# A change to a kernel

A Trainium2 kernel in raw Bass for eight cores. Each change is traced through the code before it is run; then its result is given, and at the end why.

## The inputs

From the reference program:

~~~python
kernel_name = 'mk_macaron_d1_jaxref_1024_4acb8f'
def setup_inputs(seed: int = 0):
    np.random.seed(seed)
    _w = jnp.asarray
    def _L0_attn_setup():
        import jax, jax.numpy as jnp
        import numpy as np
        N_HEADS = 16
        key = jax.random.key(seed)
        k1, k2 = jax.random.split(key)
        B, N, D = (2, 2048, 1024)
        hidden_states = jax.random.normal(k1, (B, N, D), dtype=jnp.float32)
        std = 0.02 / np.sqrt(2.0 * 24 * D)
        queries_weight = jax.random.normal(k2, (D, D), dtype=jnp.float32) * std
        return {'hidden_states': hidden_states, 'queries_weight': queries_weight}
    _L0_attn_in = _L0_attn_setup()
    def _L0_ffn_setup():
        import jax, jax.numpy as jnp
        import numpy as np
        B, N, D = (4, 2048, 1024)
        SPARSITY = 0.01
        key = jax.random.key(seed)
        k1, k2, k3 = jax.random.split(key, 3)
        x = jax.random.normal(k1, (B, N, D), dtype=jnp.float32)
        spatial = jax.random.normal(k2, (D, D), dtype=jnp.float32) * 0.02
        freq = jnp.fft.fft(spatial, axis=-1)
        k = int(D * SPARSITY)
        mag = jnp.abs(freq)
        kth = jax.lax.top_k(mag, k)[0][:, -1:]
        w_sparse = jnp.where(mag >= kth, freq, 0.0 + 0j)
        bias = jax.random.normal(k3, (D,), dtype=jnp.float32) * 0.01
        return {'x': x, 'w_freq_real': jnp.real(w_sparse).astype(jnp.float32), 'w_freq_imag': jnp.imag(w_sparse).astype(jnp.float32), 'bias': bias}
    _L0_ffn_in = _L0_ffn_setup()
    _d = {
        "L0_attn_hidden_states": _L0_attn_in["hidden_states"],
        "L0_attn_queries_weight": _L0_attn_in["queries_weight"],
        "L0_ffn_w_freq_real": _L0_ffn_in["w_freq_real"],
        "L0_ffn_w_freq_imag": _L0_ffn_in["w_freq_imag"],
        "L0_ffn_bias": _L0_ffn_in["bias"],
    }
    _x0 = _d["L0_attn_hidden_states"]
    _d["L0_attn_hidden_states"] = jax.random.normal(jax.random.fold_in(jax.random.key(seed), 1), (8, 4096, 1024), dtype=_x0.dtype)
    del _x0
    return _d
~~~

## The kernel

This version passes the check below. Parts that the changes do not touch are left out, as marked.

~~~python
import contextlib
import numpy as np
import concourse.bass as bass
import concourse.mybir as mybir
from concourse.bass_utils import run_bass_kernel_spmd
F32 = mybir.dt.float32
F16 = mybir.dt.float16
F32R = mybir.dt.float32r
BF16 = mybir.dt.bfloat16
AF = mybir.ActivationFunctionType
ALU = mybir.AluOpType
AX = mybir.AxisListType
D = 1024
T = 4096
NG = T // 128
NP = NG // 2
NH = 16
EPS = 1e-5
SPL = 128.0
SPH = 80.0
WS = 256.0
QK = 1.0 / 512.0
VS = 8.0
VA = (1.0 - 1.0 / (VS * VS)) ** 0.5
TINY = 1e-36
TS = 4096.0
NSLOT = 6
RING = [(1, 0), (1, 1)]
# ... lines 29 to 32 left out
RPOS = {item: i + 2 for i, item in enumerate(RING)}
BANKS = [0, 1, 4, 5, 2, 3, 6, 7]
GSLOT = {(0, 0): 0, (1, 0): 512, (1, 1): 1024, (0, 1): 1536}
def build_program():
    nc = bass.Bass("TRN2", target_bir_lowering=False)
    d_x = nc.dram_tensor("x", [T, D], F32, kind="ExternalInput")
    d_wq = nc.dram_tensor("wq", [D, D], F32, kind="ExternalInput")
    d_wra = nc.dram_tensor("wra", [512, D], F32, kind="ExternalInput")
    d_wrb = nc.dram_tensor("wrb", [512, D], F32, kind="ExternalInput")
    d_wia = nc.dram_tensor("wia", [512, D], F32, kind="ExternalInput")
    d_wib = nc.dram_tensor("wib", [512, D], F32, kind="ExternalInput")
    d_row0 = nc.dram_tensor("row0", [1, 2 * D], F32, kind="ExternalInput")
    d_bias = nc.dram_tensor("bias", [D], F32, kind="ExternalInput")
    d_tab = nc.dram_tensor("tab", [D, 1024], F16, kind="ExternalInput")
    d_mask = nc.dram_tensor("mask128", [128, 128], F32, kind="ExternalInput")
    d_id = nc.dram_tensor("ident", [128, 128], F32, kind="ExternalInput")
    d_out = nc.dram_tensor("out", [T, D], F32, kind="ExternalOutput")
    with contextlib.ExitStack() as S0:
        E0 = S0.enter_context
        with contextlib.ExitStack() as S2:
            ps_all = S2.enter_context(nc.psum_tensor("ps_all", [128, 4096], F32))
        ps_T = E0(nc.psum_tensor("ps_T", [128, 1024], F32))
        ps_A = [E0(nc.psum_tensor("ps_A0", [128, 1024], F32)),
                E0(nc.psum_tensor("ps_A1", [128, 1024], F32))]
        ps_S = E0(nc.psum_tensor("ps_S", [128, 512], F32))
        ps_B = E0(nc.psum_tensor("ps_B", [128, 512], F32))
        def sem(name):
            return E0(nc.semaphore(name))
# ... lines 61 to 98 left out
        m_mv = {k: sem("m_mv%d" % k) for k in (1, 2, 3)}
        m_ve = {k: sem("m_ve%d" % k) for k in (1, 2, 3)}
        m_rs = {k: sem("m_rs%d" % k) for k in (1, 2, 3)}
        m_n = {k: sem("m_n%d" % k) for k in (1, 2, 3)}
        m_b = {k: sem("m_b%d" % k) for k in (1, 3)}
        m_t = {k: sem("m_t%d" % k) for k in (1, 2, 3)}
        m_pu = {k: sem("m_pu%d" % k) for k in (1, 2, 3)}
# ... lines 106 to 125 left out
        s_ones = E0(nc.sbuf_tensor("s_ones", [128, 128], F32))
        smask = E0(nc.sbuf_tensor("smask", [128, 128], F32))
        sid = E0(nc.sbuf_tensor("sid", [128, 128], F32))
        gq = E0(nc.sbuf_tensor("gq", [128, 16], F32))
        sexp = E0(nc.sbuf_tensor("sexp", [128, 2], F32))
        snv = E0(nc.sbuf_tensor("snv", [128, 2], F32))
        scal = E0(nc.sbuf_tensor("scal", [128, 12], F32))
        bnst = {k: [E0(nc.sbuf_tensor("bnst%d%d" % (k, j), [128, 12], F32)) for j in range(2)]
                for k in (1, 2, 3)}
        mv = {k: [E0(nc.sbuf_tensor("mv%d%d" % (k, j), [128, 4], F32)) for j in range(2)]
              for k in (1, 2, 3)}
        rstd = {k: [E0(nc.sbuf_tensor("rstd%d%d" % (k, j), [128, 2], F32)) for j in range(2)]
                for k in (1, 2, 3)}
        with contextlib.ExitStack() as S1:
            E1 = S1.enter_context
            tst = E1(nc.sbuf_tensor("tst", [128, 8192], F16))
            fold = E1(nc.sbuf_tensor("fold", [128, 2048], F32))
            gf = E1(nc.sbuf_tensor("gf", [128, 2048], F32))
            tU = E1(nc.sbuf_tensor("tU", [128, 4096], F32R))
            tV = E1(nc.sbuf_tensor("tV", [128, 4096], F32R))
            gX = E1(nc.sbuf_tensor("gX", [128, 8192], F32R))
            gY = E1(nc.sbuf_tensor("gY", [128, 8192], F32R))
            with contextlib.ExitStack() as S4:
                row0 = S4.enter_context(nc.sbuf_tensor("row0_sb", [1, 2048], F32))
            uX = [E1(nc.sbuf_tensor("uX0", [128, 4096], F32R))]
            uY = [E1(nc.sbuf_tensor("uY0", [128, 4096], F32R))]
            with contextlib.ExitStack() as S4:
                E4 = S4.enter_context
                wst = [E4(nc.sbuf_tensor("wst0", [128, 4096], F32)),
                       E4(nc.sbuf_tensor("wst1", [128, 4096], F32))]
            uX.append(E1(nc.sbuf_tensor("uX1", [128, 4096], F32R)))
            uY.append(E1(nc.sbuf_tensor("uY1", [128, 4096], F32R)))
            junk = E1(nc.sbuf_tensor("junk", [128, 2048], F32))
        nA = [E0(nc.sbuf_tensor("nA%d" % j, [128, 1024], F32)) for j in range(2)]
        R = [E0(nc.sbuf_tensor("R%d" % j, [128, 1024], F32)) for j in range(2)]
        with contextlib.ExitStack() as S1:
            wqA = S1.enter_context(nc.sbuf_tensor("wqA", [128, 4096], F32))
        R += [E0(nc.sbuf_tensor("R%d" % j, [128, 1024], F32)) for j in range(2, NSLOT)]
        with contextlib.ExitStack() as S1:
            wqB = S1.enter_context(nc.sbuf_tensor("wqB", [128, 4096], F32))
        qU = E0(nc.sbuf_tensor("qU", [128, 2048], F16))
        qV = E0(nc.sbuf_tensor("qV", [128, 2048], F16))
        E0(nc.sbuf_tensor("pad5", [128, 1024], F32))
        qX = E0(nc.sbuf_tensor("qX", [128, 2048], F16))
        qY = E0(nc.sbuf_tensor("qY", [128, 2048], F16))
        sX = [E0(nc.sbuf_tensor("sX%d" % j, [128, 2048], F16)) for j in range(2)]
        sY = [E0(nc.sbuf_tensor("sY0", [128, 2048], F16))]
        with contextlib.ExitStack() as S1:
            vc = S1.enter_context(nc.sbuf_tensor("vc", [128, 1024], F32))
        sY.append(E0(nc.sbuf_tensor("sY1", [128, 2048], F16)))
        wMX = E0(nc.sbuf_tensor("wMX", [128, 8192], F16))
        with contextlib.ExitStack() as S1:
            vt = S1.enter_context(nc.sbuf_tensor("vt", [128, 2048], F32))
        vU = [E0(nc.sbuf_tensor("vU%d" % j, [128, 1024], F16)) for j in range(2)]
        vV = [E0(nc.sbuf_tensor("vV%d" % j, [128, 1024], F16)) for j in range(2)]
        sU = [E0(nc.sbuf_tensor("sU0", [128, 1024], F16))]
        sV = [E0(nc.sbuf_tensor("sV0", [128, 1024], F16))]
        wMY = E0(nc.sbuf_tensor("wMY", [128, 8192], F16))
        with contextlib.ExitStack() as S1:
            mst = [S1.enter_context(nc.sbuf_tensor("mst%d" % j, [128, 2048], F32))
                   for j in range(2)]
        sM = [E0(nc.sbuf_tensor("sM%d" % j, [128, 1024], F32)) for j in range(2)]
        n2 = [E0(nc.sbuf_tensor("n2%d" % j, [128, 1024], F32)) for j in range(2)]
        wQX = E0(nc.sbuf_tensor("wQX", [128, 8192], F16))
        sU.append(E0(nc.sbuf_tensor("sU1", [128, 1024], F16)))
        sV.append(E0(nc.sbuf_tensor("sV1", [128, 1024], F16)))
        E0(nc.sbuf_tensor("pad2", [128, 3072], F32))
        wQY = E0(nc.sbuf_tensor("wQY", [128, 8192], F16))
        pU = [E0(nc.sbuf_tensor("pU%d" % j, [128, 1024], F16)) for j in range(2)]
        E0(nc.sbuf_tensor("pad3", [128, 1024], F32))
        pV = [E0(nc.sbuf_tensor("pV%d" % j, [128, 1024], F16)) for j in range(2)]
        E0(nc.sbuf_tensor("pad4", [128, 1024], F32))
        pU.append(E0(nc.sbuf_tensor("pU2", [128, 1024], F16)))
        pV.append(E0(nc.sbuf_tensor("pV2", [128, 1024], F16)))
        sqj = E0(nc.sbuf_tensor("sqj", [128, 1024], F32))
        sbias = E0(nc.sbuf_tensor("sbias", [128, 1024], F32))
        block = E0(nc.Block())
        def tile128(buf, ob, j):
            return buf[:, 1024 * ob + 128 * j:1024 * ob + 128 * (j + 1)]
        def qbank(P, half):
            return 1 - half if P == NP - 1 else half
        def bank(i):
            return ps_all[:, 512 * i:512 * (i + 1)]
        def wqsrc(j):
            return (wqB if j < 4 else wqA)[:, 1024 * (j % 4):1024 * (j % 4 + 1)]
        def sc_(m, i):
            return scal[:, 6 * m + i:6 * m + i + 1]
        def sy_load(sy, g):
            sy.dma_start(R[g % NSLOT][:, :], d_x[128 * g:128 * (g + 1), :]
                         ).then_inc(m_dx[g % NSLOT], 16)
        @block.sync
        def _(sy):
            for t in range(4):
                if t >= 2:
                    sy.wait_ge(m_fold, 2 * (t - 1))
                for n, src_ in enumerate((d_wra, d_wrb, d_wia, d_wib)):
                    sy.dma_start(wst[t % 2][:, 1024 * n:1024 * (n + 1)],
                                 src_[128 * t:128 * (t + 1), :]
                                 ).then_inc((m_dwr if n < 2 else m_dwi)[t % 2], 16)
                if t == 0:
                    sy.dma_start(row0[:, :], d_row0.ap()).then_inc(m_drow, 16)
                sy.dma_start(tst[:, 2048 * t:2048 * (t + 1)].rearrange("p (n a) -> p n a", a=1024),
                             d_tab[256 * t:256 * (t + 1), :].rearrange("(n p) a -> p n a", p=128)
                             ).then_inc(m_dtab[t], 16)
            sy.dma_start(smask[:, :], d_mask.ap()).then_inc(m_dsm, 16)
            sy.dma_start(sid[:, :], d_id.ap()).then_inc(m_dsm, 16)
            sy.dma_start(sbias[:, :], d_bias.ap().unsqueeze(0).broadcast_to([128, D])
                         ).then_inc(m_dbias, 16)
            sy.wait_ge(m_tu, 4)
            sy.wait_ge(m_tv, 4)
            for g in range(2):
                sy_load(sy, g)
            sy.wait_ge(m_gx, 8)
            sy.wait_ge(m_gy, 8)
            sy.wait_ge(m_gq, 4)
            for h in range(2):
                for j in range(4):
                    if h:
                        sy.wait_ge(m_qq, j + 1)
                    r0 = 512 * h + 128 * j
                    sy.dma_start(wqA[:, 1024 * j:1024 * (j + 1)], d_wq[r0:r0 + 128, :]
                                 ).then_inc(m_dq[h], 16)
            sy.wait_ge(m_v, 4)
            for j in range(4):
                sy.dma_start(wqB[:, 1024 * j:1024 * (j + 1)], d_wq[128 * j:128 * (j + 1), :]
                             ).then_inc(m_dq[2], 16)
            sy.wait_ge(m_qx, 4)
            sy.wait_ge(m_qy, 4)
            for g in range(2, NSLOT):
                sy_load(sy, g)
            for g in range(NG - 1):
                sy.wait_ge(m_e[3], g + 1)
                sy.dma_start(d_out[128 * g:128 * (g + 1), :], R[g % NSLOT][:, :]
                             ).then_inc(m_do[g % NSLOT], 16)
                if g + NSLOT < NG:
                    sy.wait_ge(m_do[g % NSLOT], 16 * (g // NSLOT + 1))
                    sy_load(sy, g + NSLOT)
            for h in range(2):
                sy.wait_ge(m_eh, h + 1)
                sy.dma_start(d_out[128 * (NG - 1):T, 512 * h:512 * (h + 1)],
                             R[(NG - 1) % NSLOT][:, 512 * h:512 * (h + 1)]
                             ).then_inc(m_doh, 16)
            for s in range(NSLOT):
                sy.wait_ge(m_do[s], 16 * len(range(s, NG - 1, NSLOT)))
            sy.wait_ge(m_doh, 32)
            sy.wait_ge(m_dsm, 32)
            sy.wait_ge(m_dbias, 16)
        def gp_scales(gp, m, undo):
# ... lines 274 to 280 left out
            gp.tensor_scalar(sc_(m, 2), sc_(m, 0), WS * (SPH - 1.0), None,
                             op0=ALU.mult).then_inc(m_sc[m], 1)
            gp.tensor_scalar(sc_(m, 3), sc_(m, 0), WS * SPH, None,
                             op0=ALU.mult).then_inc(m_sc[m], 1)
            gp.tensor_scalar(sc_(m, 4), sc_(m, 1), undo / WS, None,
                             op0=ALU.mult).then_inc(m_sc[m], 1)
        def gp_rstd(gp, k, g):
            gp.wait_ge(m_mv[k], g + 1)
            if g >= 2:
                gp.wait_ge(m_n[k], g - 1)
            r2 = rstd[k][g % 2]
            if k == 1:
                gp.tensor_scalar(r2[:, 0:1], mv[k][g % 2][:, 1:2], EPS, None,
                                 op0=ALU.add).then_inc(m_ve[k], 1)
            else:
                vs2 = VS * VS if k == 2 else 1.0
                gp.tensor_scalar(r2[:, 0:1], mv[k][g % 2][:, 3:4], 1.0 / D / vs2, EPS / vs2,
                                 op0=ALU.mult, op1=ALU.add).then_inc(m_ve[k], 1)
            gp.wait_ge(m_ve[k], g + 1)
            gp.tensor_tensor(r2[:, 1:2], r2[:, 0:1], sexp[:, 0:1], op=ALU.pow).then_inc(m_rs[k], 1)
        def gp_bias(gp, k, g):
            r = R[g % NSLOT]
            gp.wait_ge(m_n[k], g + 1)
            gp.tensor_tensor(r[:, :], r[:, :], sbias[:, :], op=ALU.add).then_inc(m_b[k], 1)
        @block.gpsimd
        def _(gp):
            gp.memset(s_ones[:, :], 1.0).then_inc(m_ones, 1)
            gp.memset(sexp[:, 0:1], -0.5).then_inc(m_exp, 1)
            gp.memset(sexp[:, 1:2], 0.5).then_inc(m_exp, 1)
            gp.wait_ge(m_exp, 2)
            gp_rstd(gp, 1, 0)
            gp_rstd(gp, 1, 1)
            gp_scales(gp, 0, 0.5)
            gp.wait_ge(m_bh, 1)
            gp.wait_ge(m_my, 2)
            gp_bias(gp, 1, 0)
            gp.wait_ge(m_my, 4)
            gp_bias(gp, 1, 1)
            gp_scales(gp, 1, 1.0 / QK)
            gp.wait_ge(m_v, 4)
            for j in range(2):
                gp.memset(sU[j][:, :], 0.0).then_inc(m_sz, 1)
                gp.memset(sV[j][:, :], 0.0).then_inc(m_sz, 1)
            gp_rstd(gp, 2, 0)
            for P in range(NP):
                a, b, a1, b1, a2, b2 = [2 * P - 2 + i for i in range(6)]
                gp_rstd(gp, 2, b1)
                if P < NP - 1:
                    gp_rstd(gp, 1, a2)
                if P:
                    gp.wait_ge(m_n[2], b1 + 1)
                    gp_bias(gp, 3, b)
                if P < NP - 1:
                    gp_rstd(gp, 1, b2)
                    gp.wait_ge(m_n[1], b2 + 1)
                    gp_bias(gp, 1, a2)
                    gp_bias(gp, 1, b2)
                gp_rstd(gp, 3, a1)
                if P < NP - 1:
                    gp_rstd(gp, 2, a2)
                    gp.wait_ge(m_n[2], a2 + 1)
                gp_bias(gp, 3, a1)
                gp_rstd(gp, 3, b1)
            gp_bias(gp, 3, NG - 1)
        def pe_transpose(pe, k, g, src):
            pe.wait_ge(m_n[k], g + 1)
            for i in range(8):
                last = pe.matmul(ps_T[:, 128 * i:128 * (i + 1)], src[:, 128 * i:128 * (i + 1)],
                                 sid[:, :], is_transpose=True,
                                 start=(i % 4 == 0), stop=(i % 4 == 3))
            last.then_inc(m_t[k], 1)
        def pe_t_read(pe, k, g):
            pe.wait_ge(m_pu[k], g + 1)
            pe.wait_ge(m_pv[k], g + 1)
        def pe_ffn(pe, k, g, a, parts):
            i = RPOS[k, g] % 3
            for part in parts:
                if part == 0:
                    pe.wait_ge(m_pu[k], g + 1)
                if part == 4:
                    pe.wait_ge(m_pv[k], g + 1)
                plane, w = ((pU[i], wMX), (pV[i], wMY))[part // 4]
                for kb in range(2 * (part % 4), 2 * (part % 4) + 2):
                    for h in range(2):
                        last = pe.matmul(ps_A[a][:, 512 * h:512 * (h + 1)],
                                         plane[:, 128 * kb:128 * (kb + 1)],
                                         w[:, 1024 * kb + 512 * h:1024 * kb + 512 * (h + 1)],
                                         start=(part == 0 and kb == 0),
                                         stop=(part == 7 and kb == 7))
                if part == 7:
                    last.then_inc(m_f[k], 1)
        def pe_ffn_halves(pe, g, a):
            i = RPOS[3, g] % 3
            pe.wait_ge(m_pu[3], g + 1)
            for h in range(2):
                for n, (plane, w) in enumerate(((pU[i], wMX), (pV[i], wMY))):
                    if n == 1 and h == 0:
                        pe.wait_ge(m_pv[3], g + 1)
                    for kb in range(8):
                        last = pe.matmul(ps_A[a][:, 512 * h:512 * (h + 1)],
                                         plane[:, 128 * kb:128 * (kb + 1)],
                                         w[:, 1024 * kb + 512 * h:1024 * kb + 512 * (h + 1)],
                                         start=(n == 0 and kb == 0), stop=(n == 1 and kb == 7))
                last.then_inc(m_fh, 1)
        def pe_first(pe, g, blocks, opens, closes):
            i = RPOS[1, g] % 3
            if opens:
                pe.wait_ge(m_pu[1], g + 1)
            for n, (plane, w) in enumerate(((pU[i], wMX), (pV[i], wMY))):
                if opens and n:
# ... lines 391 to 400 left out
        def pe_query(pe, P, blocks):
            for ob in blocks:
                slot = ps_A[qbank(P, ob // 4)][:, 256 * (ob % 4):256 * (ob % 4 + 1)]
                for kb in range(8):
                    pe.matmul(slot, tile128(wQX, kb, ob), qU[:, 256 * kb:256 * (kb + 1)],
                              start=(kb == 0), stop=False)
                if P == 0 and ob == 0:
                    pe.wait_ge(m_pv[2], 2)
                    pe.wait_ge(m_qy, 8)
                for kb in range(8):
                    last = pe.matmul(slot, tile128(wQY, kb, ob), qV[:, 256 * kb:256 * (kb + 1)],
                                     start=False, stop=(kb == 7))
                if ob % 2:
                    last.then_inc(m_q, 1)
        def pe_score(pe, g, w):
            P, j = g // 2, g % 2
            dst = ps_T
            pe.wait_ge(m_px, 4 * P + 2 * w + 2)
            pe.wait_ge(m_py, 4 * P + 2 * w + 2)
            for p in range(4 * w, 4 * w + 4):
                t0 = 256 * p + 128 * j
                for n, (kk, qq) in enumerate(((qU, qX), (qV, qY))):
                    for half in range(2):
                        c0 = 512 * half + 128 * (p % 4)
                        rows = slice(64 * half, 64 * half + 64)
                        last = pe.matmul(dst[:, c0:c0 + 128], kk[rows, t0:t0 + 128],
                                         qq[rows, t0:t0 + 128],
                                         start=(p % 4 == 0 and n == 0), stop=(p % 4 == 3 and n == 1),
                                         tile_position=(64 * half, 0), skip_group_check=True)
            last.then_inc(m_s, 1)
# ... lines 431 to 474 left out
        def _(pe):
# ... lines 476 to 496 left out
            for at in range(4):
# ... lines 498 to 507 left out
                for i, (n, x, y) in enumerate(order):
                    if at == 2 and i == 2:
                        pe_t_read(pe, 1, 0)
                    if at == 3 and i == 3:
                        pe.wait_ge(m_vt, 6)
                        pe.wait_ge(m_qq, 8)
                        pe.matmul(ps_A[0][:, 0:8], s_ones[:, :], gq[:, 8:16], start=True,
                                  stop=True).then_inc(m_nm, 1)
                    if at == 0 and i < 2:
                        pe.wait_ge(m_ux, 8 + BANKS.index(n) + 1)
                        pe.wait_ge(m_uy, 8 + BANKS.index(n) + 1)
                    if at == 0 and i == 2:
# ... lines 520 to 523 left out
                        pe.matmul(ps_all[:, 3584:3588], s_ones[:, :], gq[:, 0:4], start=True,
                                  stop=True).then_inc(m_nm, 1)
                    b = bank(4 * (at % 2) + n)
                    for r in range(4 * y, 4 * y + 4):
# ... lines 528 to 549 left out
            for P in range(NP - 1):
# ... lines 551 to 563 left out
                    pe_ffn(pe, 3, b, 1, range(4))
                if P:
                    pe_t_read(pe, 2, b1)
                    pe_transpose(pe, 1, a2, nA[0])
                    pe_ffn(pe, 3, b, 1, range(4, 8))
                    pe.wait_ge(m_e[3], a + 1)
                else:
                    pe.wait_ge(m_pu[2], 2)
                    pe.wait_ge(m_qx, 8)
                    pe.wait_ge(m_e[1], 1)
                pe_query(pe, P, (0, 1))
                if P:
                    pe_t_read(pe, 1, a2)
                    pe_transpose(pe, 1, b2, nA[1])
                else:
                    pe_transpose(pe, 1, a2, nA[0])
                pe_query(pe, P, (2, 3))
                if P:
                    pe.wait_ge(m_e[3], b + 1)
                else:
                    pe_t_read(pe, 1, a2)
                    pe_transpose(pe, 1, b2, nA[1])
                    pe.wait_ge(m_e[1], b1 + 1)
                pe_query(pe, P, (4,))
                pe_t_read(pe, 1, b2)
                pe_score(pe, a1, 0)
                pe_query(pe, P, (5, 6))
                pe.wait_ge(m_ma, 4 * P + 1)
# ... lines 592 to 616 left out
            P = NP - 1
# ... lines 618 to 657 left out
            pe_ffn(pe, 3, a1, 0, range(4, 8))
            pe.wait_ge(m_e[3], NG - 2)
            pe_ffn_halves(pe, b1, 1)
        def sc_round(se, k, g):
            se.wait_ge(m_t[k], g + 1)
            if k == 2:
                t3 = ps_T[:, :].rearrange("p (f q) -> p f q", q=128)
                u3 = qU[:, :].rearrange("p (f q) -> p f q", q=256)
                q0 = 128 * (g % 2)
                if g >= 2:
                    se.wait_ge(m_q, 4 * (g // 2))
                    se.wait_ge(m_s, 4 * (g // 2))
                else:
                    se.wait_ge(m_qy, 6)
                se.activation(u3[:, :, q0:q0 + 128], t3, AF.Copy,
                              scale=1.0 / SPH).then_inc(m_pu[2], 1)
                if g >= 2:
                    se.wait_ge(m_o, 2 * (g - 1))
                se.activation(vU[g % 2][:, :], n2[g % 2][:, :], AF.Copy,
                              scale=VA / VS).then_inc(m_vu, 1)
                return
            i = RPOS[k, g]
            if i >= 5:
                kk, gg = RING[i - 5]
                se.wait_ge(m_f[kk], gg + 1)
            se.activation(pU[i % 3][:, :], ps_T[:, :], AF.Copy,
                          scale=1.0 / SPH).then_inc(m_pu[k], 1)
        def sc_query(se, P, b):
            se.wait_ge(m_q, 4 * P + b + 1)
            if P:
                se.wait_ge(m_o, 4 * P)
            se.activation(qX[:, 512 * b:512 * (b + 1)],
                          ps_A[qbank(P, b // 2)][:, 512 * (b % 2):512 * (b % 2 + 1)], AF.Copy,
                          scale=QK / VS * (SPH - 1.0)).then_inc(m_px, 1)
        def sc_score(se, g, w):
            n = 4 * (g // 2) + 2 * w + g % 2
            se.wait_ge(m_ma, n + 1)
            if g >= 2:
                se.wait_ge(m_o, 2 * (g - 1))
            se.activation(sX[g % 2][:, 1024 * w:1024 * (w + 1)], sM[n % 2][:, :], AF.Copy,
                          scale=VA / VS).then_inc(m_ax, 1)
        def sc_state(se, g):
            se.wait_ge(m_st, g + 1)
            if g:
                se.wait_ge(m_o, 2 * g)
            else:
                se.wait_ge(m_sz, 4)
            s4 = sU[(g + 1) % 2][:, :].rearrange("p (f h c) -> p f h c", h=2, c=64)
            for half in range(2):
                rows = slice(64 * half, 64 * half + 64)
                se.activation(s4[rows, :, half, :],
                              ps_S[rows, :].rearrange("p (f c) -> p f c", c=64),
                              AF.Copy, scale=1.0 / SPH).then_inc(m_su, 1)
        def sc_var(se, k, g):
            m = mv[k][g % 2]
            if g >= 2:
                se.wait_ge(m_n[k], g - 1)
            if k == 2:
                se.wait_ge(m_e[1], g + 1)
                se.activation(m[:, 2:3], m[:, 0:1], AF.Copy, scale=-1.0 / D).then_inc(m_mu[2], 1)
            else:
                se.wait_ge(m_e[2], 2 * g + 2)
# ... lines 720 to 722 left out
            se.activation(sqj[:, :], R[g % NSLOT][:, :], AF.Square, bias=m[:, 2:3],
                          accum_out=m[:, 3:4]).then_inc(m_mv[k], 1)
        def sc_table(se, t, plane):
            r0 = 4 * (t // 2) + t % 2
            dst, done = ((tU, m_tu), (tV, m_tv))[plane]
            se.wait_ge(m_dtab[t], 16)
            se.activation(dst[:, :].rearrange("p (r a) -> p r a", a=512)[:, r0:r0 + 3:2, :],
                          tst[:, 2048 * t:2048 * (t + 1)].rearrange(
                              "p (n a) -> p n a", a=1024)[:, :, 512 * plane:512 * (plane + 1)],
                          AF.Copy, scale=1.0 / TS).then_inc(done, 1)
        def sc_spec(se, t):
            for n, (sem_g, count) in enumerate(((m_gc, 2 * t + 2), (m_gs, 2 * t + 3))):
                se.wait_ge(sem_g, count)
                se.activation(gX[:, 2048 * t + 1024 * n:2048 * t + 1024 * (n + 1)],
                              gf[:, 1024 * n:1024 * (n + 1)], AF.Copy,
                              scale=SPL - 1.0).then_inc(m_gx, 1)
        def sc_specsum(se, t):
            if t:
                se.wait_ge(m_gq, t)
            se.activation(junk[:, :], gf[:, :], AF.Square,
                          accum_out=gq[:, t:t + 1]).then_inc(m_gq, 1)
        def sc_u(se, x, steps):
            for i in steps:
                b = BANKS[i]
                se.wait_ge(m_u, 8 * x + i + 1)
                if x:
                    se.wait_ge(m_fold, 8)
                else:
                    se.wait_ge(m_gs, 3)
                se.activation(uX[x][:, 512 * b:512 * (b + 1)], bank(b), AF.Copy,
                              scale=SPL - 1.0).then_inc(m_ux, 1)
        def sc_qsum(se, j):
            if j:
                se.wait_ge(m_qq, j)
            se.activation(junk[:, 1024:2048], wqA[:, 1024 * (j % 4):1024 * (j % 4 + 1)], AF.Square,
                          accum_out=gq[:, 8 + j:9 + j]).then_inc(m_qq, 1)
        @block.scalar
        def _(se):
# ... lines 761 to 811 left out
            for i, j in enumerate((4, 5, 6, 7, 0, 1, 2, 3)):
                if j == 0:
                    se.wait_ge(m_dq[2], 64)
                se.activation(wQX[:, 1024 * j:1024 * (j + 1)], wqsrc(j),
                              AF.Copy, scale=sc_(1, 2)).then_inc(m_qx, 1)
                if i == 5:
                    sc_var(se, 2, 0)
# ... lines 819 to 850 left out
        def ve_stats(ve, g):
            r, st = R[g % NSLOT], bnst[1][g % 2]
            ve.wait_ge(m_dx[g % NSLOT], 16 * (g // NSLOT + 1))
            for h in range(2):
                ve.bn_stats(st[:, 6 * h:6 * h + 6], r[:, 512 * h:512 * (h + 1)]
                            ).then_inc(m_bn[1], 1)
            ve.wait_ge(m_bn[1], 2 * g + 2)
            ve.bn_aggr(mv[1][g % 2][:, 0:2], st[:, :].rearrange("p (c s) -> p c s", s=6)
                       ).then_inc(m_mv[1], 1)
        def ve_norm(ve, k, g, dst):
            ve.wait_ge(m_mv[k], g + 1)
            ve.wait_ge(m_rs[k], g + 1)
            m = mv[k][g % 2]
            if k == 1:
                ve.tensor_scalar(dst[:, :], R[g % NSLOT][:, :], m[:, 0:1],
                                 rstd[k][g % 2][:, 1:2], op0=ALU.subtract,
                                 op1=ALU.mult).then_inc(m_n[k], 1)
            else:
                ve.tensor_scalar(dst[:, :], R[g % NSLOT][:, :], m[:, 2:3],
                                 rstd[k][g % 2][:, 1:2], op0=ALU.add,
                                 op1=ALU.mult).then_inc(m_n[k], 1)
        def ve_rest(ve, k, g):
            ve.wait_ge(m_pu[k], g + 1)
            if k == 2:
                q0 = 128 * (g % 2)
                t3 = ps_T[:, :].rearrange("p (f q) -> p f q", q=128)
                u3 = qU[:, :].rearrange("p (f q) -> p f q", q=256)
                v3 = qV[:, :].rearrange("p (f q) -> p f q", q=256)
                ve.scalar_tensor_tensor(v3[:, :, q0:q0 + 128],
                                        u3[:, :, q0:q0 + 128], 1.0 - SPH, t3,
                                        op0=ALU.mult, op1=ALU.add).then_inc(m_pv[2], 1)
                return
            i = RPOS[k, g] % 3
            ve.scalar_tensor_tensor(pV[i][:, :], pU[i][:, :], 1.0 - SPH,
                                    ps_T[:, :], op0=ALU.mult,
                                    op1=ALU.add).then_inc(m_pv[k], 1)
        def ve_value(ve, g):
            ve.wait_ge(m_vu, g + 1)
            if g >= 2:
                ve.wait_ge(m_o, 2 * (g - 1))
            ve.scalar_tensor_tensor(vV[g % 2][:, :], vU[g % 2][:, :], -VS * VA,
                                    n2[g % 2][:, :], op0=ALU.mult,
                                    op1=ALU.add).then_inc(m_vv, 1)
        def ve_ffn(ve, k, g, a):
            r = R[g % NSLOT]
            ve.wait_ge(m_b[k], g + 1)
            ve.wait_ge(m_f[k], g + 1)
            if k == 1:
                if g >= 2:
                    ve.wait_ge(m_mu[2], g - 1)
                ve.scalar_tensor_tensor(r[:, :], ps_A[a][:, :], sc_(0, 4), r[:, :], op0=ALU.mult,
                                        op1=ALU.add, accum_out=mv[2][g % 2][:, 0:1]
                                        ).then_inc(m_e[1], 1)
            else:
                ve.scalar_tensor_tensor(r[:, :], ps_A[a][:, :], sc_(0, 4), r[:, :], op0=ALU.mult,
                                        op1=ALU.add).then_inc(m_e[3], 1)
        def ve_query(ve, P, b):
            ve.wait_ge(m_px, 4 * P + b + 1)
            ve.scalar_tensor_tensor(qY[:, 512 * b:512 * (b + 1)],
                                    ps_A[qbank(P, b // 2)][:, 512 * (b % 2):512 * (b % 2 + 1)],
                                    QK / VS * SPH,
                                    qX[:, 512 * b:512 * (b + 1)], op0=ALU.mult,
                                    op1=ALU.subtract).then_inc(m_py, 1)
        def ve_mask(ve, g, w):
            src = ps_T
            n = 4 * (g // 2) + 2 * w + g % 2
            ve.wait_ge(m_s, n + 1)
            if n >= 2:
                ve.wait_ge(m_ax, n - 1)
                ve.wait_ge(m_ay, n - 1)
            ve.tensor_tensor(sM[n % 2][:, :].rearrange("p (h q) -> p h q", q=128),
                             src[:, :].rearrange("p (h q) -> p h q", q=128),
                             smask[:, :].unsqueeze(1).broadcast_to([128, 8, 128]),
                             op=ALU.mult).then_inc(m_ma, 1)
        def ve_score(ve, g, w):
            n = 4 * (g // 2) + 2 * w + g % 2
            ve.wait_ge(m_ma, n + 1)
            ve.wait_ge(m_ax, n + 1)
            ve.scalar_tensor_tensor(sY[g % 2][:, 1024 * w:1024 * (w + 1)],
                                    sX[g % 2][:, 1024 * w:1024 * (w + 1)], -VS * VA,
                                    sM[n % 2][:, :], op0=ALU.mult,
                                    op1=ALU.add).then_inc(m_ay, 1)
        def ve_state(ve, g):
            u4 = sU[(g + 1) % 2][:, :].rearrange("p (f h c) -> p f h c", h=2, c=64)
            v4 = sV[(g + 1) % 2][:, :].rearrange("p (f h c) -> p f h c", h=2, c=64)
            for half in range(2):
                rows = slice(64 * half, 64 * half + 64)
                ve.wait_ge(m_su, 2 * g + half + 1)
                ve.scalar_tensor_tensor(v4[rows, :, half, :], u4[rows, :, half, :], 1.0 - SPH,
                                        ps_S[rows, :].rearrange("p (f c) -> p f c", c=64),
                                        op0=ALU.mult, op1=ALU.add).then_inc(m_sv, 1)
        def ve_att(ve, g, w):
            r = R[g % NSLOT][:, 512 * w:512 * (w + 1)]
            ve.wait_ge(m_o, 2 * g + w + 1)
            if g >= 2:
                ve.wait_ge(m_mu[3], g - 1)
            ve.scalar_tensor_tensor(r, ps_B[:, :], sc_(1, 4), r, op0=ALU.mult,
                                    op1=ALU.add, accum_out=mv[3][g % 2][:, w:w + 1]
                                    ).then_inc(m_e[2], 1)
        def ve_wq(ve, i):
            j = (4, 5, 6, 7, 0, 1, 2, 3)[i]
            ve.wait_ge(m_dq[2] if j < 4 else m_dq[1], 64)
            ve.wait_ge(m_qx, i + 1)
            ve.scalar_tensor_tensor(wQY[:, 1024 * j:1024 * (j + 1)], wqsrc(j), sc_(1, 3),
                                    wQX[:, 1024 * j:1024 * (j + 1)],
                                    op0=ALU.mult, op1=ALU.subtract).then_inc(m_qy, 1)
        def ve_pairs(ve, t):
            w = wst[t % 2]
            f3 = fold[:, :].rearrange("p (h m c) -> p h m c", h=2, m=2)
            a3 = w[:, :].rearrange("p (n h c) -> p n h c", n=4, h=2)
            if t:
                ve.wait_ge(m_gs, 2 * t + 1)
            ve.wait_ge(m_dwr[t % 2], 32 * (t // 2 + 1))
            ve.tensor_tensor(f3[:, :, 0, :], a3[:, 0, :, :], a3[:, 1, :, :],
                             op=ALU.add).then_inc(m_fold, 1)
            ve.wait_ge(m_dwi[t % 2], 32 * (t // 2 + 1))
            ve.tensor_tensor(f3[:, :, 1, :], a3[:, 2, :, :], a3[:, 3, :, :],
                             op=ALU.subtract).then_inc(m_fold, 1)
# ... lines 969 to 988 left out
        def ve_grest(ve, t):
            for n in range(2):
                g0 = 2048 * t + 1024 * n
                ve.wait_ge(m_gx, 2 * t + n + 1)
                ve.scalar_tensor_tensor(gY[:, g0:g0 + 1024], gf[:, 1024 * n:1024 * (n + 1)], SPL,
                                        gX[:, g0:g0 + 1024].bitcast(F32),
                                        op0=ALU.mult, op1=ALU.subtract).then_inc(m_gy, 1)
        def ve_urest(ve, x, steps):
            for i in steps:
                b = BANKS[i]
                ve.wait_ge(m_ux, 8 * x + i + 1)
                ve.scalar_tensor_tensor(uY[x][:, 512 * b:512 * (b + 1)], bank(b), SPL,
                                        uX[x][:, 512 * b:512 * (b + 1)].bitcast(F32),
                                        op0=ALU.mult, op1=ALU.subtract).then_inc(m_uy, 1)
        @block.vector
        def _(ve):
# ... lines 1005 to 1026 left out
            for at in range(4):
# ... lines 1028 to 1047 left out
                ve.tensor_tensor(m2[:, 1024:2048], vt[:, 0:1024], vt[:, 1024:2048],
                                 op=ALU.subtract).then_inc(m_mf, 1)
                if at == 2:
                    ve.wait_ge(m_nm, 2)
                    ve.tensor_reduce(snv[:, 1:2], ps_A[0][:, 0:8], axis=AX.X,
                                     op=ALU.add).then_inc(m_nv, 1)
                for n in range(2):
# ... lines 1055 to 1058 left out
                    ve.scalar_tensor_tensor(wMY[:, 1024 * ab:1024 * (ab + 1)],
                                            m2[:, 1024 * n:1024 * (n + 1)], sc_(0, 3),
                                            wMX[:, 1024 * ab:1024 * (ab + 1)],
                                            op0=ALU.mult, op1=ALU.subtract).then_inc(m_my, 1)
            ve.wait_ge(m_dsm, 32)
            ve.wait_ge(m_sc[1], 6)
# ... lines 1065 to 1068 left out
            for P in range(NP):
                a, b, a1, b1, a2, b2 = [2 * P - 2 + i for i in range(6)]
                more = P < NP - 1
                if P:
# ... lines 1073 to 1075 left out
                    if more:
                        ve_stats(ve, a2)
                    ve.wait_ge(m_t[2], b + 1)
                    ve_norm(ve, 2, b1, n2[1])
                else:
# ... lines 1081 to 1094 left out
                        ve_rest(ve, 2, b1)
                    ve_ffn(ve, 3, a, 0)
                if more:
                    if P:
                        ve.wait_ge(m_t[3], a + 1)
                    else:
                        ve.wait_ge(m_t[1], 1)
                    ve_norm(ve, 1, a2, nA[0])
                if P and more:
                    ve_rest(ve, 2, b1)
                ve_value(ve, b1)
                if more:
                    ve_stats(ve, b2)
                    ve_rest(ve, 1, a2)
                    if P:
                        ve.wait_ge(m_t[3], b + 1)
                    else:
                        ve.wait_ge(m_t[1], 2)
                    ve_norm(ve, 1, b2, nA[1])
                    if P:
                        ve_ffn(ve, 3, b, 1)
                ve_query(ve, P, 0)
                if more:
                    ve_rest(ve, 1, b2)
# ... lines 1119 to 1132 left out
                if more:
                    ve_ffn(ve, 1, a2, 0)
                    ve_att(ve, b1, 0)
                    ve.wait_ge(m_t[1], a2 + 1)
                    ve_norm(ve, 3, a1, nA[0])
                    ve_state(ve, b1)
                    ve.wait_ge(m_t[2], a1 + 1)
                    ve_norm(ve, 2, a2, n2[0])
                    ve_att(ve, b1, 1)
                    ve_rest(ve, 3, a1)
                    ve.wait_ge(m_t[1], b2 + 1)
                    ve_norm(ve, 3, b1, nA[1])
                else:
                    ve_att(ve, b1, 0)
# ... lines 1147 to 1152 left out
            ve_ffn(ve, 3, NG - 2, 0)
            ve.wait_ge(m_b[3], NG)
            for h in range(2):
                r = R[(NG - 1) % NSLOT][:, 512 * h:512 * (h + 1)]
                ve.wait_ge(m_fh, h + 1)
                ve.scalar_tensor_tensor(r, ps_A[1][:, 512 * h:512 * (h + 1)], sc_(0, 4), r,
                                        op0=ALU.mult, op1=ALU.add).then_inc(m_eh, 1)
    return nc
_DFT_CACHE = {}
# ... lines 1162 to 1179 left out
def kernel(L0_attn_hidden_states, L0_attn_queries_weight,
# ... lines 1181 to 1198 left out
    shared = {
        "wq": wq, "bias": bias, "tab": cc["tab"], "mask128": cc["mask"], "ident": cc["ident"],
        "wra": np.ascontiguousarray(wra), "wrb": np.ascontiguousarray(wrb),
        "wia": np.ascontiguousarray(wia), "wib": np.ascontiguousarray(wib),
        "row0": np.ascontiguousarray(row0),
    }
    in_maps = []
    for b in range(8):
        in_maps.append({"x": np.ascontiguousarray(x[b]), **shared})
    res = run_bass_kernel_spmd(nc, in_maps, core_ids=list(range(8)))
    out = np.empty((8, T, D), dtype=np.float32)
    for b in range(8):
# ... lines 1211 to 1213 left out
~~~

## The check

Each version is built for the chip and then run in the instruction-level simulator with its race detector on. The run must end, and the outputs must be finite and agree with the reference within bounds. A version can fail by a data race, a semaphore race, a deadlock, NaN or inf, wrong values, a read of memory that it has not written, or a refusal by the build. The simulator fills memory that was never written with NaN and refuses most reads of bytes that still belong to an earlier tile.

## Change 1, to the kernel above

~~~diff
--- before.py
+++ after.py
@@ -36,6 +36,7 @@
 def build_program():
     nc = bass.Bass("TRN2", target_bir_lowering=False)
     d_x = nc.dram_tensor("x", [T, D], F32, kind="ExternalInput")
+    d_xt = nc.dram_tensor("xt", [T, D], F32, kind="ExternalInput")
     d_wq = nc.dram_tensor("wq", [D, D], F32, kind="ExternalInput")
     d_wra = nc.dram_tensor("wra", [512, D], F32, kind="ExternalInput")
     d_wrb = nc.dram_tensor("wrb", [512, D], F32, kind="ExternalInput")
@@ -99,6 +100,10 @@
         m_mv = {k: sem("m_mv%d" % k) for k in (1, 2, 3)}
         m_ve = {k: sem("m_ve%d" % k) for k in (1, 2, 3)}
         m_rs = {k: sem("m_rs%d" % k) for k in (1, 2, 3)}
+        m_dt = [sem("m_dt%d" % i) for i in range(2)]
+        m_dg = sem("m_dg")
+        m_rb = sem("m_rb")
+        m_xr = sem("m_xr")
         m_n = {k: sem("m_n%d" % k) for k in (1, 2, 3)}
         m_b = {k: sem("m_b%d" % k) for k in (1, 3)}
         m_t = {k: sem("m_t%d" % k) for k in (1, 2, 3)}
@@ -136,6 +141,7 @@
               for k in (1, 2, 3)}
         rstd = {k: [E0(nc.sbuf_tensor("rstd%d%d" % (k, j), [128, 2], F32)) for j in range(2)]
                 for k in (1, 2, 3)}
+        dg = E0(nc.sbuf_tensor("dg", [128, 256], F32))
         with contextlib.ExitStack() as S1:
             E1 = S1.enter_context
             tst = E1(nc.sbuf_tensor("tst", [128, 8192], F16))
@@ -189,7 +195,8 @@
         wQX = E0(nc.sbuf_tensor("wQX", [128, 8192], F16))
         sU.append(E0(nc.sbuf_tensor("sU1", [128, 1024], F16)))
         sV.append(E0(nc.sbuf_tensor("sV1", [128, 1024], F16)))
-        E0(nc.sbuf_tensor("pad2", [128, 3072], F32))
+        xT = [E0(nc.sbuf_tensor("xT%d" % j, [128, 1024], F32)) for j in range(2)]
+        E0(nc.sbuf_tensor("pad2", [128, 1024], F32))
         wQY = E0(nc.sbuf_tensor("wQY", [128, 8192], F16))
         pU = [E0(nc.sbuf_tensor("pU%d" % j, [128, 1024], F16)) for j in range(2)]
         E0(nc.sbuf_tensor("pad3", [128, 1024], F32))
@@ -213,6 +220,8 @@
         def sy_load(sy, g):
             sy.dma_start(R[g % NSLOT][:, :], d_x[128 * g:128 * (g + 1), :]
                          ).then_inc(m_dx[g % NSLOT], 16)
+        def sy_xt(sy, g):
+            sy.dma_start(xT[g % 2][:, :], d_xt[128 * g:128 * (g + 1), :]).then_inc(m_dt[g % 2], 16)
         @block.sync
         def _(sy):
             for t in range(4):
@@ -253,7 +262,12 @@
             sy.wait_ge(m_qy, 4)
             for g in range(2, NSLOT):
                 sy_load(sy, g)
+                if g < 4:
+                    sy_xt(sy, g)
             for g in range(NG - 1):
+                if g + 4 < NG:
+                    sy.wait_ge(m_xr, g + 1)
+                    sy_xt(sy, g + 4)
                 sy.wait_ge(m_e[3], g + 1)
                 sy.dma_start(d_out[128 * g:128 * (g + 1), :], R[g % NSLOT][:, :]
                              ).then_inc(m_do[g % NSLOT], 16)
@@ -349,6 +363,12 @@
                                  sid[:, :], is_transpose=True,
                                  start=(i % 4 == 0), stop=(i % 4 == 3))
             last.then_inc(m_t[k], 1)
+        def pe_spread(pe, g):
+            pe.wait_ge(m_dg, 2 * (g - 1))
+            pe.matmul(ps_T[:, 0:256], s_ones[:, :], dg[:, :], start=True,
+                      stop=True).then_inc(m_rb, 1)
+        def pe_spread_read(pe, g):
+            pe.wait_ge(m_n[1], g + 1)
         def pe_t_read(pe, k, g):
             pe.wait_ge(m_pu[k], g + 1)
             pe.wait_ge(m_pv[k], g + 1)
@@ -564,7 +584,7 @@
                     pe_ffn(pe, 3, b, 1, range(4))
                 if P:
                     pe_t_read(pe, 2, b1)
-                    pe_transpose(pe, 1, a2, nA[0])
+                    pe_spread(pe, a2)
                     pe_ffn(pe, 3, b, 1, range(4, 8))
                     pe.wait_ge(m_e[3], a + 1)
                 else:
@@ -573,19 +593,19 @@
                     pe.wait_ge(m_e[1], 1)
                 pe_query(pe, P, (0, 1))
                 if P:
-                    pe_t_read(pe, 1, a2)
-                    pe_transpose(pe, 1, b2, nA[1])
+                    pe_spread_read(pe, a2)
+                    pe_spread(pe, b2)
                 else:
-                    pe_transpose(pe, 1, a2, nA[0])
+                    pe_spread(pe, a2)
                 pe_query(pe, P, (2, 3))
                 if P:
                     pe.wait_ge(m_e[3], b + 1)
                 else:
-                    pe_t_read(pe, 1, a2)
-                    pe_transpose(pe, 1, b2, nA[1])
+                    pe_spread_read(pe, a2)
+                    pe_spread(pe, b2)
                     pe.wait_ge(m_e[1], b1 + 1)
                 pe_query(pe, P, (4,))
-                pe_t_read(pe, 1, b2)
+                pe_spread_read(pe, b2)
                 pe_score(pe, a1, 0)
                 pe_query(pe, P, (5, 6))
                 pe.wait_ge(m_ma, 4 * P + 1)
@@ -659,7 +679,8 @@
             pe.wait_ge(m_e[3], NG - 2)
             pe_ffn_halves(pe, b1, 1)
         def sc_round(se, k, g):
-            se.wait_ge(m_t[k], g + 1)
+            direct = k == 1 and g >= 2
+            se.wait_ge(m_n[1] if direct else m_t[k], g + 1)
             if k == 2:
                 t3 = ps_T[:, :].rearrange("p (f q) -> p f q", q=128)
                 u3 = qU[:, :].rearrange("p (f q) -> p f q", q=256)
@@ -680,7 +701,8 @@
             if i >= 5:
                 kk, gg = RING[i - 5]
                 se.wait_ge(m_f[kk], gg + 1)
-            se.activation(pU[i % 3][:, :], ps_T[:, :], AF.Copy,
+            src = nA[g % 2] if direct else ps_T
+            se.activation(pU[i % 3][:, :], src[:, :], AF.Copy,
                           scale=1.0 / SPH).then_inc(m_pu[k], 1)
         def sc_query(se, P, b):
             se.wait_ge(m_q, 4 * P + b + 1)
@@ -869,6 +891,26 @@
                 ve.tensor_scalar(dst[:, :], R[g % NSLOT][:, :], m[:, 2:3],
                                  rstd[k][g % 2][:, 1:2], op0=ALU.add,
                                  op1=ALU.mult).then_inc(m_n[k], 1)
+        def ve_diag(ve, g):
+            m, r = mv[1][g % 2], rstd[1][g % 2]
+            ve.wait_ge(m_mv[1], g + 1)
+            ve.wait_ge(m_rs[1], g + 1)
+            if g > 2:
+                ve.wait_ge(m_rb, g - 2)
+            ve.tensor_scalar(dg[:, 0:128], sid[:, :], r[:, 1:2], None,
+                             op0=ALU.mult).then_inc(m_dg, 1)
+            ve.tensor_scalar(dg[:, 128:256], sid[:, :], r[:, 1:2], m[:, 0:1],
+                             op0=ALU.mult, op1=ALU.mult).then_inc(m_dg, 1)
+        def ve_normt(ve, g):
+            dst = nA[g % 2][:, :].rearrange("p (k q) -> p k q", q=128)
+            x3 = xT[g % 2][:, :].rearrange("p (k q) -> p k q", q=128)
+            ve.wait_ge(m_rb, g - 1)
+            ve.wait_ge(m_dt[g % 2], 16 * (g // 2))
+            ve.tensor_tensor(dst, x3, ps_T[:, 0:128].unsqueeze(1).broadcast_to([128, 8, 128]),
+                             op=ALU.mult).then_inc(m_xr, 1)
+            ve.wait_ge(m_xr, g - 1)
+            ve.tensor_tensor(dst, dst, ps_T[:, 128:256].unsqueeze(1).broadcast_to([128, 8, 128]),
+                             op=ALU.subtract).then_inc(m_n[1], 1)
         def ve_rest(ve, k, g):
             ve.wait_ge(m_pu[k], g + 1)
             if k == 2:
@@ -881,8 +923,9 @@
                                         op0=ALU.mult, op1=ALU.add).then_inc(m_pv[2], 1)
                 return
             i = RPOS[k, g] % 3
+            src = nA[g % 2] if k == 1 and g >= 2 else ps_T
             ve.scalar_tensor_tensor(pV[i][:, :], pU[i][:, :], 1.0 - SPH,
-                                    ps_T[:, :], op0=ALU.mult,
+                                    src[:, :], op0=ALU.mult,
                                     op1=ALU.add).then_inc(m_pv[k], 1)
         def ve_value(ve, g):
             ve.wait_ge(m_vu, g + 1)
@@ -1095,24 +1138,26 @@
                         ve_rest(ve, 2, b1)
                     ve_ffn(ve, 3, a, 0)
                 if more:
+                    ve_diag(ve, a2)
+                if P and more:
+                    ve_rest(ve, 2, b1)
+                if more:
                     if P:
                         ve.wait_ge(m_t[3], a + 1)
                     else:
                         ve.wait_ge(m_t[1], 1)
-                    ve_norm(ve, 1, a2, nA[0])
-                if P and more:
-                    ve_rest(ve, 2, b1)
+                    ve_normt(ve, a2)
                 ve_value(ve, b1)
                 if more:
                     ve_stats(ve, b2)
                     ve_rest(ve, 1, a2)
+                    ve_diag(ve, b2)
                     if P:
+                        ve_ffn(ve, 3, b, 1)
                         ve.wait_ge(m_t[3], b + 1)
                     else:
                         ve.wait_ge(m_t[1], 2)
-                    ve_norm(ve, 1, b2, nA[1])
-                    if P:
-                        ve_ffn(ve, 3, b, 1)
+                    ve_normt(ve, b2)
                 ve_query(ve, P, 0)
                 if more:
                     ve_rest(ve, 1, b2)
@@ -1133,14 +1178,14 @@
                 if more:
                     ve_ffn(ve, 1, a2, 0)
                     ve_att(ve, b1, 0)
-                    ve.wait_ge(m_t[1], a2 + 1)
+                    ve.wait_ge(m_pu[1], a2 + 1)
                     ve_norm(ve, 3, a1, nA[0])
                     ve_state(ve, b1)
                     ve.wait_ge(m_t[2], a1 + 1)
                     ve_norm(ve, 2, a2, n2[0])
                     ve_att(ve, b1, 1)
                     ve_rest(ve, 3, a1)
-                    ve.wait_ge(m_t[1], b2 + 1)
+                    ve.wait_ge(m_pu[1], b2 + 1)
                     ve_norm(ve, 3, b1, nA[1])
                 else:
                     ve_att(ve, b1, 0)
@@ -1204,7 +1249,9 @@
     }
     in_maps = []
     for b in range(8):
-        in_maps.append({"x": np.ascontiguousarray(x[b]), **shared})
+        xt = x[b].reshape(NG, 128, 8, 128).transpose(0, 3, 2, 1).reshape(T, D)
+        in_maps.append({"x": np.ascontiguousarray(x[b]), "xt": np.ascontiguousarray(xt),
+                        **shared})
     res = run_bass_kernel_spmd(nc, in_maps, core_ids=list(range(8)))
     out = np.empty((8, T, D), dtype=np.float32)
     for b in range(8):
~~~

### Trace

1. The hunks, in order.
 - New input `d_xt` [4096, 1024] F32.
 - Five semaphores: `m_dt[0..1]`, `m_dg`, `m_rb`, `m_xr`.
 - `dg` [128, 256] F32, allocated before the stage-1 buffers.
 - `xT0`, `xT1` (4 KiB each) taken out of `pad2`, 3072 to 1024 columns.
 - `sy_xt`, plus its calls before and inside the output loop.
 - `pe_spread` writes `ps_T[:, 0:256]`; `pe_spread_read` waits `m_n[1]`. They replace the k=1 transposes and `pe_t_read(1, ...)` in the P loop.
 - `sc_round` and `ve_rest` read `nA[g % 2]` for k=1, g>=2.
 - `ve_diag`, `ve_normt` replace `ve_norm(1, ...)`; `ve_ffn(3, b, 1)` moves ahead of the second one.
 - Two `m_t[1]` waits become `m_pu[1]`.
 - The host builds `xt`.

2. Space. Main region in KiB: nA and R 32, qU to sY 36 (pad5 included), wMX 16, vU to sV0 12, wMY 16, sM and n2 16, wQX 16, sU1/sV1 4, xT+pad2 12, wQY 16, pU to pV2 20 with pads, sqj and sbias 8: 204 KiB = 208896 B. The small ones are 1536+64+8+8+48+288+96+48 = 2096 B, and `dg` 1024 B. Rounding each small buffer to 64 B gives 212864. The Trainium skill's SBUF page gives that usable size, about 208 KiB.

3. What did the xT bytes hold before? Relative to the stage-1 base, `uX0` is 128..144 KiB and `uY0` 144..160. sU1/sV1 are 144..148, so xT is 148..156, inside `uY0`. Adding `dg` ahead of both chains shifts them equally. Could the first `sy_xt` land while PE still reads `uY0`? The sync queue has passed `sy.wait_ge(m_v, 4)` and the `m_qx`/`m_qy` waits. The increments of `m_v` are in omitted lines. The printed GPSIMD memset of sU1/sV1 reuses the same `uY0` behind that same `m_v` count of 4, and `m_qx` gates the load as well. No printed line shows a fault here.

4. xT traffic. Before the loop, xt(2) goes to xT0 and xt(3) to xT1. At g=0 `sy.wait_ge(m_xr, 1)` is met by the first op of `ve_normt(2)`, its only reader, then xt(4) is issued. Middle, g=14: m_xr>=15 is normt(16), then xt(18) to xT0. Last, g=27: m_xr>=28 is normt(29), then xt(31). The reader waits `m_dt[g % 2] >= 16*(g//2)`: 16 for g=2, 32 for g=4, 240 for g=31. Two DMAs never share a semaphore in flight, since the next is issued after a reader that waited for the full count.

5. Can the sync queue deadlock? Iteration g holds its output store for normt(g+2). `ve_ffn(3, a)` runs at P with a=2P-2, and normt(a+2) ran at P-1. xt(a2) with a2=a+4 needs iteration a, behind `m_e[3] >= a`, the previous P's `ve_ffn(3, b)`. xt(b2) needs iteration b, behind `m_e[3] >= a+1`, which `ve_ffn(3, a, 0)` gives earlier in the same trip. No cycle.

6. dg counts. `ve_diag(2)` raises `m_dg` to 2 and pe_spread(2) waits 2*(2-1)=2; for g=3 it is 4, for g=31 it is 60. Overwrite: `if g > 2: ve.wait_ge(m_rb, g - 2)`; g=3 waits 1, spread(2) done. `ve_normt(g)` waits m_rb>=g-1: 1 for g=2, 30 for g=31. The sources are ready: `ve.wait_ge(m_dsm, 32)` covers `sid`, and `m_mv[1]` and `m_rs[1]` cover the scalars. Reuse of `rstd[1]` is guarded by gp_rstd's `m_n[k] >= g-1`, which is normt(g-2), after diag(g-2).

7. Operands. The matmul is [128,128] by [128,256] F32 into 1 KiB of one bank, with start set. Each output column sums ones times a diagonal, so columns hold rstd[q] and rstd[q]*mean[q] on all partitions. Each tensor_tensor has one PSUM input only, and all inputs start at partition 0. The two pointer scalars of `ve_diag` are both F32. `s_ones` was already used by PE.

8. Values. Host `transpose(0, 3, 2, 1)` makes xt[g, p, k, q] = x[128g+q, 128k+p]. The old transpose put src[q, 128i+p] at `ps_T[p, 128i+q]`: the same layout. x*r - r*mean is the norm. The in-place second op waits `m_xr >= g-1` (1 at g=2), so the same-engine read after write is fenced by the first op's own increment.

9. ps_T reuse, P>0. pe_spread(a2) follows `pe_t_read(2, b1)`. spread(b2) follows m_n[1]>=a2+1, given by normt's last read. pe_score follows m_n[1]>=b2+1. At P=0 the first spread follows m_pu[2]>=2 and, inside pe_query, m_pv[2]>=2. sc_round and ve_rest no longer read ps_T for these tiles, so dropping `pe_t_read(1, ...)` exposes no reader.

10. Did the dropped waits also order something else? ve_rest(1, b2) came after ve_query(P, 0), so PE once learned that ps_A's first bank was drained. `pe_score` itself waits `m_py >= 4P+2`, covering queries 0 and 1. `pe_ffn` has its own pu/pv waits. `pe_first` waits m_pu itself; its second wait is partly left out.

11. nA reuse. normt(a2) waits m_t[3]>=a+1 (m_t[1]>=1 at P=0), so PE has finished with nA[0]. sc_round reads after m_n[1]; ve_rest waits m_pu[1]. `ve_norm(3, a1, nA[0])` now waits m_pu[1]>=a2+1, the Scalar read; ve_rest is covered too, since `pe_score(a1, 0)` waits for the `m_py` of the later `ve_query(P, 1)` and `ve_mask(a1, 0)` waits for that score's `m_s`. nA[1] goes the same way with b2.

12. Does the reorder deadlock P>0? Vector: diag(a2), rest(2,b1), normt(a2), value, stats(b2), rest(1,a2), diag(b2), ffn(3,b), normt(b2). PE reaches `pe_ffn(3, b, 1, range(4, 8))` after spread(a2), needing only diag(a2) and rest(2,b1), both earlier. GPSIMD: bias(3,b) needs m_n[2]>=b1+1, already done; rstd(1,b2) needs stats(b2), before diag(b2). spread(b2) needs normt(a2) and diag(b2), both before ffn. All edges point backward.

13. m_t[1] now stops at 2. The printed remaining waits ask for 1 and 2, at P=0 only. Other waits in omitted body lines cannot be checked. gp_bias(1) still follows m_n[1], which comes after stats, the remaining Vector read of R.

14. Weighing: no failing schedule appears. The riskiest access is the first xT load over `uY0`, ordered by `sy.wait_ge(m_v, 4)`; next is the ps_T handover, closed by `pe_spread_read`. The space margin is under 1 KiB but positive. The forecast is that the version will pass, with the residual risk in the omitted lines.

Verdict before the run: it passes the check (chance of passing: 87 in 100).

### Result

The version passed the check. It also gave the right result on a Trainium2 chip.

## Why change 1 passed

A near version failed with a data race:

~~~text
RaceCondition: Single-core race (core 0)
READ(nA0) without proper synchronization with prior op WRITE(nA0) which is DVE instruction #106, but this READ is only synchronized with DVE instructions through #105.
Prior Instruction I-12175 : DVE TensorTensor out=[dt.float32@nA0_set:[[1024, 128], [1, 1024]]] in=[dt.float32@xT0_set:[[1024, 128], [1, 1024]], dt.float32@ps_T_set:[[1024, 128], [0, 8], [1, 128]]] op=AluOpType.mult  update:S[m_xr]++1
Current Instruction I-12176 : DVE TensorTensor out=[dt.float32@nA0_set:[[1024, 128], [1, 1024]]] in=[dt.float32@nA0_set:[[1024, 128], [1, 1024]], dt.float32@ps_T_set+128:[[1024, 128], [0, 8], [1, 128]]] op=AluOpType.subtract  update:S[m_n1]++1
~~~

From that version to this one:

~~~diff
--- before.py
+++ after.py
@@ -266,7 +266,7 @@
                     sy_xt(sy, g)
             for g in range(NG - 1):
-                if g >= 2 and g + 2 < NG:
-                    sy.wait_ge(m_xr, g - 1)
-                    sy_xt(sy, g + 2)
+                if g + 4 < NG:
+                    sy.wait_ge(m_xr, g + 1)
+                    sy_xt(sy, g + 4)
                 sy.wait_ge(m_e[3], g + 1)
                 sy.dma_start(d_out[128 * g:128 * (g + 1), :], R[g % NSLOT][:, :]
@@ -909,4 +909,5 @@
             ve.tensor_tensor(dst, x3, ps_T[:, 0:128].unsqueeze(1).broadcast_to([128, 8, 128]),
                              op=ALU.mult).then_inc(m_xr, 1)
+            ve.wait_ge(m_xr, g - 1)
             ve.tensor_tensor(dst, dst, ps_T[:, 128:256].unsqueeze(1).broadcast_to([128, 8, 128]),
                              op=ALU.subtract).then_inc(m_n[1], 1)
~~~

The easiest place to break is `ve_normt`. Its second `tensor_tensor` reads `dst`, which its first has just written, and both run on VectorE. The line between them, `ve.wait_ge(m_xr, g - 1)`, keeps it right. Only the first op of each `ve_normt` raises `m_xr`, and the calls run g = 2, 3, ..., 31, so that op brings the count to exactly g - 1: 1 at g=2, 30 at g=31. An earlier tile's op leaves at most g - 2, so the wait can be met only by the op whose result is read.

The near version lacked that line. Its message names the pair: I-12176 (`subtract`, reading `nA0`) after I-12175 (`mult`, writing `nA0`), synchronized only through DVE #105 while the write is #106. The mult already carried `m_xr`++1; only the sync queue waited on it, for its loads, and nothing on the Vector queue did. Being next on one queue did not count as order. The diff's other hunk changes only the sync queue and leaves this pair as it was. By the printed order it removes a second fault: in the near version xt(4) stood behind `m_e[3]` >= 2, which `ve_ffn(ve, 3, b, 1)` with b=1 gives only after `ve_normt` at g=4, a deadlock that the race was reported ahead of.

The deciding rule is on the VectorE page of the Trainium skill: the DRAIN does not make a same-engine read-after-write safe, and a semaphore does. The message applies the same rule. That page's measured stale reads are a `[P,1]` statistic and the tail of a tile just written; whether this full-tile read in the same order goes stale on the chip is not shown, since the near version was not run there. The version with the wait gave the right result on a chip.

The trace in hindsight. The forecast was right. Step 8 decided it: "the same-engine read after write is fenced by the first op's own increment", with m_xr at 1 for g=2, which recounts correctly. Step 13 is loose: its "at P=0 only" overlooks `sc_round`, which still waits `m_t[1]` for tiles 0 and 1, and for tile 0 before the P loop, since `pe_t_read(pe, 1, 0)` there needs its `m_pu[1]`; the counts asked are still 1 and 2. Recounted and agreeing: 212016 B, or 212864 rounded, against about 208 KiB; `m_dg` 60 and `m_rb` 30 at g=31; `m_dt` 240 at g=31.

Step 14 ranks the first xT load and the `ps_T` handover as riskiest, though the near run broke at the pair step 8 closed. Steps 3 and 13 rested on left-out lines: the increments of `m_v`, and the callers of waits on `m_t[1]`. The pass settles those doubts, and the build the space margin, for this version.

To carry over. When one VectorE op is replaced by two that chain through the same buffer, check that between them stands an explicit drain or a wait on a semaphore that shows the first complete, and that the awaited count cannot be reached by an earlier iteration's op.
